# Softmax maximum subtraction moved from GpSimd tensor ops to GpSimd-issued accumulating DMAs, with new semaphores, schedule entries and a negated maximum

A Trainium2 kernel in raw Bass, reviewed for correctness before it was run.

## The reference

~~~python
import numpy as np
import jax
import jax.numpy as jnp
def _softmax(x, axis=-1):
    return jax.nn.softmax(x, axis=axis)
def _gelu(x):
    return jax.nn.gelu(x, approximate=True)
def _silu(x):
    return jax.nn.silu(x)
def _sigmoid(x):
    return jax.nn.sigmoid(x)
def _layernorm(x, axis=-1, eps=1e-05):
    m = jnp.mean(x, axis=axis, keepdims=True)
    v = jnp.var(x, axis=axis, keepdims=True)
    return (x - m) / jnp.sqrt(v + eps)
def _scatter_add(tgt, idx, src, axis=0):
    return tgt.at[idx].add(src)
def _segment_sum(src, seg, n):
    return jax.ops.segment_sum(src, seg, n)
kernel_name = 'mk_conv_preact_d2_conv_nhwc384_r4_81de7d'
def setup_inputs(seed: int=0):
    np.random.seed(seed)
    _w = jnp.asarray
    def _rec_inputs():
        import jax
        import jax.numpy as jnp
        _gk = jax.random.key(seed)
        x = -0.0001476 + 0.9999 * jax.random.normal(jax.random.fold_in(_gk, 1), (32, 56, 56, 96), jnp.float32)
        return x
    x = _rec_inputs()
    def _L0_conv_setup():
        import jax, jax.numpy as jnp
        import numpy as np
        B, H, W, C = (32, 56, 56, 96)
        HEADS, K, PAD, STRIDE = (12, 3, 1, 2)
        KK = K * K
        key = jax.random.key(seed)
        ks = jax.random.split(key, 5)
        x = jax.random.normal(ks[0], (B, H, W, C), jnp.float32)
        W_v = jax.random.normal(ks[1], (C, C), jnp.float32) / np.float32(np.sqrt(C))
        W_a = jax.random.normal(ks[2], (C, KK * KK * HEADS), jnp.float32) / np.float32(np.sqrt(C))
        b_a = jnp.zeros((KK * KK * HEADS,), jnp.float32)
        W_o = jax.random.normal(ks[3], (C, C), jnp.float32) / np.float32(np.sqrt(C))
        b_o = jnp.zeros((C,), jnp.float32)
        return {'x': x, 'W_v': W_v, 'W_a': W_a, 'b_a': b_a, 'W_o': W_o, 'b_o': b_o}
    _L0_conv_all = _L0_conv_setup()
    _L0_conv_in = {k: v for k, v in _L0_conv_all.items() if k in ('W_v', 'W_a', 'b_a', 'W_o', 'b_o')}
    del _L0_conv_all
    def _L1_conv_setup():
        import jax, jax.numpy as jnp
        import numpy as np
        from jax import lax
        key = jax.random.key(seed)
        k1, k2 = jax.random.split(key)
        x = jax.random.normal(k1, (16, 28, 28, 96), dtype=jnp.float32)
        w = jax.random.normal(k2, (3, 3, 96, 1), dtype=jnp.float32)
        return {'x': x, 'w': w}
    _L1_conv_all = _L1_conv_setup()
    _L1_conv_in = {k: v for k, v in _L1_conv_all.items() if k in ('w',)}
    del _L1_conv_all
    return {'x': x, 'L0_conv_W_v': _L0_conv_in['W_v'], 'L0_conv_W_a': _L0_conv_in['W_a'], 'L0_conv_b_a': _L0_conv_in['b_a'], 'L0_conv_W_o': _L0_conv_in['W_o'], 'L0_conv_b_o': _L0_conv_in['b_o'], 'L1_conv_w': _L1_conv_in['w']}
def reference(x, L0_conv_W_v, L0_conv_W_a, L0_conv_b_a, L0_conv_W_o, L0_conv_b_o, L1_conv_w):
    import jax
    import jax.numpy as jnp
    def _L0_conv_ref(x, W_v, W_a, b_a, W_o, b_o):
        import jax, jax.numpy as jnp
        import numpy as np
        B, H, W, C = (32, 56, 56, 96)
        HEADS, K, PAD, STRIDE = (12, 3, 1, 2)
        KK = K * K
        b, hh, ww, c = x.shape
        hd = c // HEADS
        h, w = (-(-hh // STRIDE), -(-ww // STRIDE))
        scale = hd ** (-0.5)
        ii = (jnp.arange(h) * STRIDE)[:, None] + jnp.arange(K)
        jj = (jnp.arange(w) * STRIDE)[:, None] + jnp.arange(K)
        v = x @ W_v
        v_pad = jnp.pad(v, ((0, 0), (PAD, PAD), (PAD, PAD), (0, 0)))
        v_patch = v_pad[:, ii[:, :, None, None], jj[None, None, :, :], :]
        v_un = v_patch.transpose(0, 1, 3, 2, 4, 5).reshape(b, h * w, KK, HEADS, hd).transpose(0, 3, 1, 2, 4)
        x_pool = x.reshape(b, h, STRIDE, w, STRIDE, c).mean(axis=(2, 4))
        a = x_pool @ W_a + b_a
        a = a.reshape(b, h * w, HEADS, KK, KK).transpose(0, 2, 1, 3, 4)
        a = jax.nn.softmax(a * scale, axis=-1)
        out = jnp.einsum('bnpqk,bnpkd->bnpqd', a, v_un)
        out = out.transpose(0, 2, 3, 1, 4).reshape(b, h, w, K, K, c).transpose(0, 1, 3, 2, 4, 5)
        folded = jnp.zeros((b, hh + 2 * PAD, ww + 2 * PAD, c), x.dtype)
        folded = folded.at[:, ii[:, :, None, None], jj[None, None, :, :], :].add(out)
        y = folded[:, PAD:PAD + hh, PAD:PAD + ww, :]
        return y @ W_o + b_o
    def _L1_conv_ref(x, w):
        import jax, jax.numpy as jnp
        import numpy as np
        from jax import lax
        kh, kw, C, mult = w.shape
        w_clip = jnp.clip(w, -1.0, 1.0)
        binary_kernel = w_clip + lax.stop_gradient(jnp.sign(w_clip) - w_clip)
        k = binary_kernel.reshape(kh, kw, 1, C * mult)
        out = lax.conv_general_dilated(x, k, window_strides=(1, 1), padding='SAME', rhs_dilation=(1, 1), dimension_numbers=('NHWC', 'HWIO', 'NHWC'), feature_group_count=C)
        return out
    def _gn(v, G=32, eps=1e-05):
        B_, H_, W_, C_ = v.shape
        g = v.reshape(B_, H_, W_, G, C_ // G)
        m = jnp.mean(g, axis=(1, 2, 4), keepdims=True)
        s = jnp.var(g, axis=(1, 2, 4), keepdims=True)
        return ((g - m) / jnp.sqrt(s + eps)).reshape(v.shape)
    def _ln_c(v, eps=1e-06):
        m = jnp.mean(v, axis=-1, keepdims=True)
        s = jnp.var(v, axis=-1, keepdims=True)
        return (v - m) / jnp.sqrt(s + eps)
    def _ln_t(v, eps=1e-05):
        m = jnp.mean(v, axis=-1, keepdims=True)
        s = jnp.var(v, axis=-1, keepdims=True)
        return (v - m) / jnp.sqrt(s + eps)
    def _to_tokens(v):
        B_, H_, W_, C_ = v.shape
        return v.reshape(B_, H_ * W_, C_)
    def _from_tokens(t, like):
        return t.reshape(like.shape)
    x = x + _L0_conv_ref(_gn(x), L0_conv_W_v, L0_conv_W_a, L0_conv_b_a, L0_conv_W_o, L0_conv_b_o)
    x = x + _L1_conv_ref(_gn(x), L1_conv_w)
    return x
_drawn_inputs = setup_inputs
def setup_inputs(seed=0):
    import zlib
    import numpy as np
    out = dict(_drawn_inputs(seed))
    spreads = {'L0_conv_b_a': (0.0, 0.58), 'L0_conv_b_o': (0.0, 0.1)}
    factors = {}
    for name, (base, spread) in spreads.items():
        noise = np.random.default_rng([zlib.crc32(name.encode()), seed]).standard_normal(out[name].shape)
        drawn = base * np.exp(spread * noise) if base else spread * noise
        out[name] = jnp.asarray(drawn.astype(out[name].dtype))
    for name, factor in factors.items():
        out[name] = (out[name] * factor).astype(out[name].dtype)
    return out
~~~

## The kernel before

This version passed the check below.

~~~python
import concourse.bass as bass
from concourse import mybir
from contextlib import ExitStack
BATCH, SIDE, CH = 32, 56, 96
HEADS, DIM, TAPS = 12, 8, 3
GROUP = 3
WIN = SIDE // 2
GRID = WIN + 1
PIX = SIDE * SIDE
PAD_P = SIDE + 2
PAD_V = SIDE + 3
TP, TT = 112, PIX // 112
HALF = WIN // 2
UNIT = HALF * WIN
ROWS = (HALF + 1, HALF)
PIX0 = (0, SIDE // 2 - 1)
PIXN = (SIDE // 2 + 2, SIDE // 2 + 1)
V_ROWS = 2 * (HALF - 1) + 5
KK = TAPS * TAPS
QN = KK * HEADS
PN = TAPS * HEADS
SCALE = float(DIM) ** -0.5
AXIS = {
    0: [(0, [(0, 1, 0)]), (1, [(0, 1, 1)]), (2, [(0, 1, 2)])],
    1: [(0, [(0, 2, 0)]), (1, [(0, 2, 1)]), (2, [(0, 2, 2), (1, 0, 0)]), (3, [(1, 0, 1)]), (4, [(1, 0, 2)])],
}
CLASSES = [(1, 1), (1, 0), (0, 1), (0, 0)]
TERMS = [(c, rv, cv, [(r, cols[0], TAPS if len(cols) == 2 else cols[0][1]) for r in rows])
         for c, (pr, pc) in enumerate(CLASSES) for rv, rows in AXIS[pr] for cv, cols in AXIS[pc]]
SLOTS = len(TERMS) // 2
LAST = [max(n for n, t in enumerate(TERMS) if t[0] == c) // 2 for c in range(4)]
BODY = 2 * SLOTS
LAG = 3
PRODUCTS = 4
V_CUTS = ((0, 8, 16, 23, 30), (0, 8, 15, 22, 29))
PARTS = 2
STACKED = PARTS * (TAPS + 1) * HEADS
SELS = TAPS + 1
PART_UP = 4096.0
V, LOG, IN, OUT, GA, GB = "values", "logits", "in", "out", "mean", "variance"
MAX, SUM, INV = "maximum", "sum", "inverse"
SUB, MUL, LOW = "less the maximum", "times the inverse", "second part"
EXP, UP, HIGH = "exponential", "scaled up", "first part"
AT = {
    "not pre": (0, 3, 8, 9, 10, 14, 15, 16, 22, 28, 33, 39, 46, 51, 54),
    V: ((27, 30, 33, 33), (62, 63, 65, 67)),
    LOG: ((19, 19, 21, 21, 21, 22, 22, 23, 23), (39, 39, 42, 43, 48, 48, 48, 51, 53)),
    IN: (5, 7, 7, 8, 9, 10, 10),
    OUT: (55, 56, 56, 57, 59, 59, 60),
    GA: (13, 5),
    GB: (17, 10),
    "gn scale": (15, 9),
    "squares": (13, 7),
    "pooled": (9, 34),
    "pool normed": (17, 37),
    MAX: ((24, 24, 27, 27), (56, 57, 57, 58)),
    SUB: ((26, 27, 28, 29, 30, 30, 32, 33, 34), (58, 59, 59, 62, 64, 64, 64, 65, 66)),
    EXP: ((33, 36, 37), (64, 65, 67)),
    SUM: ((36, 37, 38, 39), (70, 71, 73, 73)),
    INV: ((41, 43), (74, 75)),
    UP: ((42,), (76,)),
    MUL: ((44, 44, 45, 46, 47, 47, 48, 48, 49), (75, 76, 77, 78, 78, 79, 82, 83, 84)),
    HIGH: ((47, 48, 49), (81, 83, 86)),
    LOW: ((48, 49, 51, 51, 52, 52, 53, 54, 54), (81, 81, 84, 84, 85, 87, 88, 88, 88)),
    "normed": (18, 33),
    "start x1": 4,
    "start acc": 1,
    "rimmed": 10,
    "centred": (12, 14, 15),
    "taps": (14, 17, 18, 18, 19, 20, 20, 21, 25, 29, 30, 31, 32, 34, 35, 45, 48, 48, 48, 50, 50, 52, 53, 53),
}
PRE = [g for g in range(BODY)
       if TERMS[2 * (g % SLOTS)][0] == TERMS[2 * (g % SLOTS) + 1][0] and g not in AT["not pre"]]
CUTS = (0, 19, 38, SIDE)
TAP_N = 3 * (KK - 1)
assert len(AT["taps"]) == TAP_N
def pieces(*kinds):
    return sorted([(at % BODY, at // BODY, kind, h, n) for kind in kinds for h in range(2)
                   for n, at in enumerate(AT[kind][h])], key=lambda p: p[0])
USES = sorted(pieces(V, LOG) + [(at, 0, kind, g, 0) for kind in (GA, GB) for g, at in enumerate(AT[kind])]
              + [(at, 0, kind, 0, n) for kind in (IN, OUT) for n, at in enumerate(AT[kind])], key=lambda p: p[0])
assert len(USES) % 2 == 0
SOFT = pieces(MAX, SUM, INV)
FINE = pieces(SUB, MUL, LOW)
SMOOTH = pieces(EXP, UP, HIGH)
def done(listed, home, *what):
    n = next(n for n, p in enumerate(listed) if p[2:] == what)
    return upto(len(listed), home + listed[n][1], n + 1)
def upto(per_body, i, n):
    return (i + 1) * per_body + n
def build_program(nc, x, W_v, W_a, b_a, W_o, b_o, w_conv, ident, group, select, out):
    F32, F16 = mybir.dt.float32, mybir.dt.float16
    ALU, ACT, AX = mybir.AluOpType, mybir.ActivationFunctionType, mybir.AxisListType
    ctx = ExitStack()
    with ctx:
        def sb(name, shape, dt=F32):
            return ctx.enter_context(nc.sbuf_tensor(name, shape, dt))
        def sem(name):
            return ctx.enter_context(nc.semaphore(name))
        idn = sb("idn", [TP, TP])
        grp = sb("grp", [CH, CH])
        sel = sb("sel", [STACKED, SELS, CH], F16)
        wv = sb("wv", [CH, CH])
        wo = sb("wo", [CH, CH])
        wa = sb("wa", [CH, KK, KK, HEADS])
        ba = sb("ba", [QN, KK])
        bo = sb("bo", [CH, 1])
        wc = sb("wc", [CH, KK])
        sg = sb("sg", [CH, KK])
        sg2 = sb("sg2", [CH, KK])
        half_neg = sb("half_neg", [CH, 1])
        eps = sb("eps", [CH, 1])
        quarter = sb("quarter", [CH, 1])
        one = sb("one", [CH, 1])
        centre = sb("centre", [CH, 3])
        tok_in = sb("tok_in", [TP, TT, CH])
        tok_out = sb("tok_out", [TP, 2, 4, CH])
        X0 = sb("X0", [CH, PIX])
        XN = sb("XN", [CH, PIXN[0], SIDE])
        X1 = sb("X1", [CH, SIDE, SIDE])
        ACC = sb("ACC", [CH, SIDE, SIDE])
        XP = sb("XP", [CH, PAD_P, PAD_P])
        VAL = [sb(f"VAL{h}", [CH, V_ROWS, PAD_V]) for h in range(2)]
        pc = sb("pc", [CH, PIXN[0], WIN])
        pooled = sb("pooled", [CH, ROWS[0], WIN])
        att = [sb(f"att{h}", [QN, KK, ROWS[h] * WIN]) for h in range(2)]
        top = [sb(f"top{h}", [QN, ROWS[h] * WIN]) for h in range(2)]
        parts = [sb(f"part{p}", [QN, KK, ROWS[0], GRID], F16) for p in range(PARTS)]
        stack = [sb(f"stack{h}", [STACKED, TAPS, KK, HALF + 1, GRID], F16) for h in range(2)]
        prod = sb("prod", [CH, PRODUCTS, 2, UNIT])
        sums = sb("sums", [CH, 2, 7])
        squares = sb("squares", [CH, 2, 2])
        spill = sb("spill", [CH, 7])
        nmean = sb("nmean", [CH, 2])
        gvar = sb("gvar", [CH, 2])
        gve = sb("gve", [CH, 2])
        rstd = sb("rstd", [CH, 2])
        rstd_4 = sb("rstd_4", [CH, 1])
        shift = sb("shift", [CH, 2])
        bc = [ctx.enter_context(nc.psum_tensor(f"bc{b}", [128, 2, 512], F32)) for b in range(2)]
        acc = [ctx.enter_context(nc.psum_tensor(f"acc{b}", [128, 512], F32)) for b in range(2)]
        side = [ctx.enter_context(nc.psum_tensor(f"side{b}", [128, 512], F32)) for b in range(2)]
        weights_in = sem("weights_in")
        weights_up = sem("weights_up")
        pads_zero = sem("pads_zero")
        rims_zero = sem("rims_zero")
        bcast_full = sem("bcast_full")
        prod_ready = sem("prod_ready")
        summed = sem("summed")
        y_added = sem("y_added")
        side_full = sem("side_full")
        side_read = sem("side_read")
        xn_ready = sem("xn_ready")
        pool_step = sem("pool_step")
        pool_normed = sem("pool_normed")
        soft_step = sem("soft_step")
        fine_step = sem("fine_step")
        smooth_step = sem("smooth_step")
        pre_added = sem("pre_added")
        stacked = [sem(f"stacked{h}") for h in range(2)]
        gn_square = sem("gn_square")
        gn_scale = sem("gn_scale")
        acc_init = sem("acc_init")
        x1_init = sem("x1_init")
        xp_ready = sem("xp_ready")
        centred = sem("centred")
        tapped = sem("tapped")
        x_in = sem("x_in")
        y_out = [sem(f"y_out{b}") for b in range(2)]
        N_W = 8 + KK
        N_PADS = 4 + 2 + PARTS
        RESTACK = 16 * 4 * PARTS * TAPS // 2
        x_v = x.rearrange("b h w c -> b (h w) c").rearrange("b (p t) c -> b p t c", t=TT)
        out_v = out.rearrange("b h w c -> b (h w) c").rearrange("b (p t) c -> b p t c", t=TT)
        X0t = X0[:, :].rearrange("c (p t) -> c t p", t=TT)
        ACCf = ACC[:, :, :].rearrange("c h w -> c (h w)")
        ACCt = ACCf.rearrange("c (p t) -> c t p", t=TT)
        X0i = X0[:, :].rearrange("c (h w) -> c h w", w=SIDE)
        wa_in = X1[:, :, :].rearrange("c h w -> c (h w)")[:, 0:KK * QN]
        sel_in = ACCf[0:STACKED, 0:SELS * CH].rearrange("r (s c) -> r s c", c=CH)
        def a4(h):
            return att[h][:, :, :].rearrange("r k (i j) -> r k i j", j=WIN)
        def use_on(use, s1, s2, cv):
            _, late, kind, which, _ = use
            if kind == OUT or (kind in (GA, GB) and which == 1):
                return cv
            return s2 if late else s1
        def chunks(kind, g):
            return 1 if g else (7 if kind == GA else 2)
        def store_no(i, k):
            return 16 * ((4 - k % 2) * (i - 1) + k // 2 + 1)
        def until(eng, sm, value):
            if not isinstance(value, int) or value > 0:
                eng.wait_ge(sm, value)
        def skip(eng, sm, n=1):
            eng.drain().then_inc(sm, n)
        def steps(eng, body):
            body(-1, True, False, False)
            body(0, True, True, False)
            with eng.Fori(1, BATCH - 1) as i:
                body(i, True, True, True)
            body(BATCH - 1, False, True, True)
            body(BATCH, False, False, True)
        block = ctx.enter_context(nc.Block())
        @block.sync
        def _(sp):
            for dst, src in ((idn[:, :], ident), (grp[:, :], group), (wv[:, :], W_v), (wo[:, :], W_o),
                             (bo[:, :], b_o.rearrange("(c o) -> c o", o=1)),
                             (wa_in, W_a)):
                sp.dma_start(dst, src).then_inc(weights_in, 16)
            sp.dma_start(sel_in, select).then_inc(weights_in, 16)
            ba_v = b_a.rearrange("(n q k) -> q n k", n=HEADS, q=KK)
            for q in range(KK):
                sp.dma_start(ba[q * HEADS:(q + 1) * HEADS, :], ba_v[q]).then_inc(weights_in, 16)
            sp.dma_start(wc[:, :], w_conv).then_inc(weights_in, 16)
            for b in range(2):
                sp.sem_inc(y_out[b], 16)
            def restack(home, h):
                for p, (sm, listed, last) in enumerate(((smooth_step, SMOOTH, (HIGH, h, 2)),
                                                        (fine_step, FINE, (LOW, h, KK - 1)))):
                    until(sp, sm, done(listed, home, *last))
                    for q in range(TAPS):
                        sp.dma_start(stack[h][p * PN:(p + 1) * PN, q, :, 0:ROWS[h], :],
                                     parts[p][q * PN:(q + 1) * PN, :, 0:ROWS[h], :]).then_inc(stacked[h], 16)
                        row = PARTS * PN + p * HEADS
                        n = ROWS[h] * GRID - 1
                        sp.dma_start(
                            stack[h][row:row + HEADS, q].rearrange("r (a b) i j -> r a b (i j)", b=TAPS)[:, :, 2, 0:n],
                            parts[p][q * PN:q * PN + HEADS].rearrange("r (a b) i j -> r a b (i j)", b=TAPS)[:, :, 0, 1:n + 1],
                        ).then_inc(stacked[h], 16)
            def body(i, s1, s2, cv):
                if s1:
                    until(sp, side_full, done(USES, i - 1, IN, 0, 6))
                    sp.dma_start(tok_in[:, :, :], x_v[i + 1]).then_inc(x_in, 16)
                if not s2 and not cv:
                    sp.wait_ge(rims_zero, 2)
                if s2:
                    restack(i - 1, 1)
                if s1:
                    restack(i, 0)
            steps(sp, body)
            for b in range(2):
                sp.wait_ge(y_out[b], store_no(BATCH + 1, b))
        @block.gpsimd
        def _(pool):
            nc.gpsimd.memset(half_neg[:, :], -0.5).then_inc(pads_zero, 1)
            nc.gpsimd.memset(quarter[:, :], 0.25).then_inc(pads_zero, 1)
            nc.gpsimd.memset(one[:, :], 1.0).then_inc(pads_zero, 1)
            nc.gpsimd.memset(eps[:, :], 1e-5).then_inc(pads_zero, 1)
            for h in range(2):
                nc.gpsimd.memset(VAL[h][:, :, :], 0.0).then_inc(pads_zero, 1)
            for p in range(PARTS):
                nc.gpsimd.memset(parts[p][:, :, :, :], 0.0).then_inc(pads_zero, 1)
            pool.wait_ge(pads_zero, N_PADS)
            pool.wait_ge(weights_up, 8)
            def pooling(i, h):
                n = 0 if h == 0 else 2
                until(pool, side_read, done(USES, i, IN, 0, 6))
                until(pool, pool_step, upto(4, i, n))
                r0 = 2 * (HALF if h else 0)
                nr = 2 * min(ROWS[h], WIN)
                xv = X0i[:, r0:r0 + nr, :].rearrange("c r (w two) -> c r w two", two=2)
                nc.gpsimd.tensor_tensor(pc[:, 0:nr, :], xv[:, :, :, 0], xv[:, :, :, 1],
                                        ALU.add).then_inc(pool_step, 1)
                until(pool, pool_step, upto(4, i, n + 1))
                until(pool, side_full, done(USES, i if h else i - 1, LOG, 1 - h, KK - 1))
                pv = pc[:, 0:nr, :].rearrange("c (r two) w -> c r two w", two=2)
                nc.gpsimd.tensor_tensor(pooled[:, 0:ROWS[h], :], pv[:, :, 0, :], pv[:, :, 1, :],
                                        ALU.add).then_inc(pool_step, 1)
            def fine(home, what, h, k):
                if what == SUB:
                    if k == 0:
                        until(pool, soft_step, done(SOFT, home, MAX, h, 3))
                    nc.gpsimd.tensor_tensor(att[h][:, k, :], att[h][:, k, :], top[h][:, :],
                                            ALU.subtract).then_inc(fine_step, 1)
                elif what == MUL:
                    if k == 0:
                        until(pool, smooth_step, done(SMOOTH, home, UP, h, 0))
                    nc.gpsimd.tensor_tensor(att[h][:, k, :], att[h][:, k, :], top[h][:, :],
                                            ALU.mult).then_inc(fine_step, 1)
                else:
                    until(pool, smooth_step, done(SMOOTH, home, HIGH, h, k // 3))
                    low, high = (parts[p][:, k, 0:ROWS[h], 0:WIN] for p in (1, 0))
                    nc.gpsimd.tensor_tensor(low, a4(h)[:, k], high,
                                            ALU.subtract).then_inc(fine_step, 1)
            def pre_add(i, g):
                until(pool, prod_ready, upto(BODY, i, g + 1))
                p = prod[:, g % PRODUCTS, :, :]
                nc.gpsimd.tensor_tensor(p[:, 0, :], p[:, 0, :], p[:, 1, :], ALU.add).then_inc(pre_added, 1)
            def norm_scale(i, g):
                n = 0 if g else 6
                c = slice(g, g + 1)
                until(pool, side_read, done(USES, i, GB, g, 0))
                nc.gpsimd.tensor_tensor(gve[:, c], eps[:, :], gvar[:, c], ALU.subtract).then_inc(gn_scale, 1)
                until(pool, gn_scale, upto(10, i, n + 1))
                nc.gpsimd.tensor_tensor(rstd[:, c], gve[:, c], half_neg[:, :], ALU.pow).then_inc(gn_scale, 1)
                until(pool, gn_scale, upto(10, i, n + 2))
                nc.gpsimd.tensor_tensor(shift[:, c], nmean[:, c], rstd[:, c], ALU.mult).then_inc(gn_scale, 1)
                if g:
                    s = sg[:, KK // 2:KK // 2 + 1]
                    nc.gpsimd.tensor_tensor(centre[:, 0:1], s, rstd[:, c], ALU.mult).then_inc(gn_scale, 1)
                    until(pool, gn_scale, upto(10, i, n + 4))
                    nc.gpsimd.tensor_tensor(centre[:, 1:2], centre[:, 0:1], one[:, :], ALU.add).then_inc(gn_scale, 1)
                    nc.gpsimd.tensor_tensor(centre[:, 2:3], s, shift[:, c], ALU.mult).then_inc(gn_scale, 1)
                else:
                    nc.gpsimd.tensor_tensor(rstd_4[:, :], rstd[:, c], quarter[:, :], ALU.mult).then_inc(gn_scale, 1)
            def body(i, s1, s2, cv):
                for g in range(BODY):
                    h, s = divmod(g, SLOTS)
                    if g in PRE:
                        if s2:
                            pre_add(i, g)
                        elif g == PRE[0]:
                            skip(pool, pre_added, len(PRE))
                    for at, late, *what in FINE:
                        if at == g:
                            if s2 if late else s1:
                                fine(i - late, *what)
                            else:
                                skip(pool, fine_step)
                    for at, do, sm, n, which in ((AT["gn scale"][1], lambda: norm_scale(i, 1), gn_scale, 6, cv),
                                                 (AT["gn scale"][0], lambda: norm_scale(i, 0), gn_scale, 4, s1),
                                                 (AT["pooled"][0], lambda: pooling(i, 0), pool_step, 2, s1),
                                                 (AT["pooled"][1], lambda: pooling(i, 1), pool_step, 2, s1)):
                        if at == g:
                            if which:
                                do()
                            else:
                                skip(pool, sm, n)
            steps(pool, body)
        @block.scalar
        def _(act):
            act.wait_ge(weights_in, 16 * N_W)
            def read_use(i, n, late, kind, which, k):
                bank = side[n % 2]
                until(act, side_full, upto(len(USES), i, n + 1))
                if kind == V:
                    h = which
                    r0, r1 = V_CUTS[h][k], V_CUTS[h][k + 1]
                    if k == 0:
                        until(act, prod_ready, upto(BODY, i - late, BODY if h else SLOTS))
                    top_row = 1 - h
                    ins = nc.scalar.activation(
                        VAL[h][:, top_row + r0:top_row + r1, 1:1 + SIDE],
                        bank[0:CH, 0:(r1 - r0) * SIDE].rearrange("c (r w) -> c r w", w=SIDE), ACT.Identity)
                elif kind == LOG:
                    h, cols = which, ROWS[which] * WIN
                    until(act, fine_step, done(FINE, i - 1, LOW, h, k))
                    ins = nc.scalar.activation(att[h][:, k, :], bank[0:QN, 0:cols],
                                               ACT.Identity, bias=ba[:, k:k + 1])
                elif kind == IN:
                    if k == 0:
                        until(act, x1_init, upto(1, i, 1))
                        until(act, pool_step, upto(4, i, 0))
                    ins = nc.scalar.activation(X0t[:, 4 * k:4 * k + 4, :],
                                               bank[0:CH, 0:4 * TP].rearrange("c (t p) -> c t p", t=4), ACT.Identity,
                                               accum_out=sums[:, 0, k:k + 1])
                elif kind == OUT:
                    act.wait_ge(y_out[k % 2], store_no(i, k))
                    ins = nc.scalar.activation(tok_out[:, k % 2, :, :],
                                               bank[0:TP, 0:4 * CH].rearrange("p (t c) -> p t c", t=4), ACT.Identity)
                else:
                    g = which
                    n_in = chunks(kind, g)
                    ins = nc.scalar.activation(spill[:, 0:n_in], bank[0:CH, 0:n_in], ACT.Identity,
                                               accum_out=(nmean if kind == GA else gvar)[:, g:g + 1])
                ins.then_inc(side_read, 1)
            def store(i, k):
                until(act, side_read, done(USES, i, OUT, 0, k))
                act.dma_start(out_v[i - 1, :, 4 * k:4 * k + 4, :], tok_out[:, k % 2, :, :]).then_inc(y_out[k % 2], 16)
            def smooth(home, what, h, n):
                if what == EXP:
                    a = att[h][:, 3 * n:3 * n + 3, :]
                    until(act, fine_step, done(FINE, home, SUB, h, 3 * n + 2))
                    ins = nc.scalar.activation(a, a, ACT.Exp, scale=SCALE)
                elif what == UP:
                    until(act, soft_step, done(SOFT, home, INV, h, 1))
                    ins = nc.scalar.activation(top[h][:, :], top[h][:, :], ACT.Identity, scale=PART_UP)
                else:
                    until(act, fine_step, done(FINE, home, MUL, h, 3 * n + 2))
                    if n == 0:
                        until(act, stacked[1 - h], RESTACK * (home + 1 + h))
                        until(act, bcast_full, upto(BODY, home, BODY if h else SLOTS))
                    ins = nc.scalar.activation(parts[0][:, 3 * n:3 * n + 3, 0:ROWS[h], 0:WIN], a4(h)[:, 3 * n:3 * n + 3],
                                               ACT.Identity)
                ins.then_inc(smooth_step, 1)
            def normed(i, h):
                if h == 0:
                    until(act, gn_scale, upto(10, i, 10))
                until(act, side_read, done(USES, i if h else i - 1, V, 1 - h, 3))
                rows = slice(PIX0[h], PIX0[h] + PIXN[h])
                nc.scalar.activation(XN[:, 0:PIXN[h], :], X0i[:, rows, :], ACT.Identity,
                                     bias=shift[:, 0:1], scale=rstd[:, 0:1]).then_inc(xn_ready, 1)
            def pool_norm(i, h):
                until(act, gn_scale, upto(10, i, 10))
                until(act, pool_step, upto(4, i, 2 * h + 2))
                p = pooled[:, 0:ROWS[h], :]
                nc.scalar.activation(p, p, ACT.Identity, bias=shift[:, 0:1],
                                     scale=rstd_4[:, :]).then_inc(pool_normed, 1)
            def start_acc(i):
                until(act, y_added, upto(8, i, 0))
                nc.scalar.activation(ACC[:, :, :], X1[:, :, :], ACT.Identity,
                                     accum_out=sums[:, 1, 0:1]).then_inc(acc_init, 1)
            def square_1(i):
                until(act, side_read, done(USES, i, GA, 1, 0))
                until(act, tapped, upto(TAP_N, i, 0))
                nc.scalar.activation(XP[:, 1:1 + SIDE, 1:1 + SIDE], ACC[:, :, :], ACT.Square, bias=nmean[:, 1:2],
                                     accum_out=squares[:, 1, 0:1]).then_inc(gn_square, 1)
            def square_0(i, n):
                if n == 0:
                    until(act, side_read, done(USES, i, GA, 0, 0))
                    until(act, side_read, done(USES, i - 1, V, 1, 3))
                else:
                    until(act, gn_square, upto(3, i, 2))
                rows = slice(n * WIN, (n + 1) * WIN)
                nc.scalar.activation(XN[:, 0:WIN, :], X0i[:, rows, :], ACT.Square, bias=nmean[:, 0:1],
                                     accum_out=squares[:, 0, n:n + 1]).then_inc(gn_square, 1)
            def start_x1(i):
                until(act, acc_init, upto(1, i, 1))
                until(act, side_read, done(USES, i - 1, IN, 0, 6))
                nc.scalar.activation(X1[:, :, :], X0i, ACT.Identity, bias=bo[:, 0:1]).then_inc(x1_init, 1)
            def rimmed(i):
                until(act, gn_scale, upto(10, i, 3))
                nc.scalar.activation(XP[:, 1:1 + SIDE, 1:1 + SIDE], ACC[:, :, :], ACT.Identity,
                                     bias=shift[:, 1:2], scale=rstd[:, 1:2]).then_inc(xp_ready, 1)
            def centre_tap(i, part):
                until(act, gn_scale, upto(10, i, 6))
                until(act, xp_ready, upto(1, i, 1))
                a = ACC[:, CUTS[part]:CUTS[part + 1], :]
                nc.scalar.activation(a, a, ACT.Identity, bias=centre[:, 2:3], scale=centre[:, 1:2]).then_inc(centred, 1)
            def body(i, s1, s2, cv):
                more = [(at, smooth, (i - late, *what), smooth_step, s2 if late else s1) for at, late, *what in SMOOTH]
                more += [(AT["squares"][0], square_0, (i, n), gn_square, s1) for n in range(2)]
                more += [(AT["start acc"], start_acc, (i,), acc_init, cv), (AT["start x1"], start_x1, (i,), x1_init, s2),
                        (AT["squares"][1], square_1, (i,), gn_square, cv),
                         *((at, centre_tap, (i, n), centred, cv) for n, at in enumerate(AT["centred"])),
                         (AT["rimmed"], rimmed, (i,), xp_ready, cv),
                         *((AT["pool normed"][h], pool_norm, (i, h), pool_normed, s1) for h in range(2))]
                more += [(AT["normed"][h], normed, (i, h), xn_ready, s1) for h in range(2)]
                for g in range(BODY):
                    if g == AT[V][0][0] and not s2 and not cv:
                        act.wait_ge(pads_zero, N_PADS)
                    for n, use in enumerate(USES):
                        if use[0] == g:
                            if use_on(use, s1, s2, cv):
                                read_use(i, n, *use[1:])
                            else:
                                skip(act, side_read)
                            if use[2] == OUT and cv:
                                store(i, use[4])
                    for at, do, what, sm, on in more:
                        if at == g:
                            if on:
                                do(*what)
                            else:
                                skip(act, sm)
            steps(act, body)
        @block.vector
        def _(dve):
            dve.wait_ge(weights_in, 16 * N_W)
            nc.vector.tensor_copy(wa[:, :, :, :], wa_in.rearrange("c (n q k) -> c k q n", n=HEADS, q=KK)).then_inc(
                weights_up, 1)
            nc.vector.tensor_copy(sel[:, :, :], sel_in).then_inc(weights_up, 1)
            nc.vector.tensor_scalar(wc[:, :], wc[:, :], -1.0, 1.0, ALU.max, ALU.min).then_inc(weights_up, 1)
            dve.wait_ge(weights_up, 3)
            nc.vector.tensor_scalar(sg[:, :], wc[:, :], 0.0, None, ALU.is_gt).then_inc(weights_up, 1)
            nc.vector.tensor_scalar(sg2[:, :], wc[:, :], 0.0, None, ALU.is_lt).then_inc(weights_up, 1)
            dve.wait_ge(weights_up, 5)
            nc.vector.tensor_tensor(sg[:, :], sg[:, :], sg2[:, :], ALU.subtract).then_inc(weights_up, 1)
            dve.wait_ge(weights_up, 6)
            nc.vector.tensor_tensor(sg[:, :], sg[:, :], wc[:, :], ALU.subtract).then_inc(weights_up, 1)
            dve.wait_ge(weights_up, 7)
            nc.vector.tensor_tensor(sg[:, :], sg[:, :], wc[:, :], ALU.add).then_inc(weights_up, 1)
            for h in range(2):
                nc.vector.memset(stack[h][:, :, :, :, :], 0.0).then_inc(rims_zero, 1)
            nc.vector.memset(XP[:, :, :], 0.0).then_inc(rims_zero, 1)
            dve.wait_ge(weights_up, 8)
            def product(i, g):
                h, s = divmod(g, SLOTS)
                if s == 0:
                    until(dve, side_read, done(USES, i - 1, V, h, 3))
                (_, r0, c0, _), (_, r1, c1, _) = TERMS[2 * s:2 * s + 2]
                v0 = VAL[h][:, r0:r0 + 2 * HALF - 1:2, c0:c0 + 2 * WIN - 1:2]
                v = bass.AP(v0.tensor, v0.offset, [v0.ap[0], [(r1 - r0) * PAD_V + c1 - c0, 2], *v0.ap[1:]])
                until(dve, bcast_full, upto(BODY, i, g + 1))
                until(dve, summed, upto(BODY, i, g + 1 - PRODUCTS))
                b = bc[g % 2][0:CH, :, 0:UNIT].rearrange("c a (i j) -> c a i j", j=WIN)
                nc.vector.tensor_tensor(prod[:, g % PRODUCTS, :, :].rearrange("c a (i j) -> c a i j", j=WIN),
                                        b, v, ALU.mult).then_inc(prod_ready, 1)
            def add_class(i, h, c):
                until(dve, summed, upto(BODY, i, h * SLOTS + LAST[c] + 1))
                if h == 0 and c == 0:
                    until(dve, x1_init, upto(1, i, 1))
                pr, pq = CLASSES[c]
                r0 = 2 * HALF * h + pr
                xv = X1[:, r0:r0 + 2 * HALF - 1:2, pq:pq + 2 * WIN - 1:2]
                nc.vector.tensor_tensor(xv, acc[c % 2][0:CH, 0:UNIT].rearrange("c (i j) -> c i j", j=WIN), xv,
                                        ALU.add).then_inc(y_added, 1)
            def soft(home, what, h, n):
                w = ROWS[h] * WIN
                c = slice(n * w // 4, (n + 1) * w // 4)
                by_window = att[h][:, :, :].rearrange("r k n -> r n k")
                if what == MAX:
                    if n == 0:
                        until(dve, side_read, done(USES, home, LOG, h, KK - 1))
                        until(dve, fine_step, done(FINE, home - 1, MUL, h, KK - 1))
                    ins = nc.vector.tensor_reduce(top[h][:, c], by_window[:, c, :], AX.X, ALU.max)
                elif what == SUM:
                    if n == 0:
                        until(dve, smooth_step, done(SMOOTH, home, EXP, h, 2))
                    ins = nc.vector.tensor_reduce(top[h][:, c], by_window[:, c, :], AX.X, ALU.add)
                else:
                    c = slice(n * w // 2, (n + 1) * w // 2)
                    until(dve, soft_step, done(SOFT, home, SUM, h, 2 * n + 1))
                    ins = nc.vector.reciprocal(top[h][:, c], top[h][:, c])
                ins.then_inc(soft_step, 1)
            def tap(i, n):
                t, part = divmod(n, 3)
                t += t >= KK // 2
                ty, tx = divmod(t, TAPS)
                r0, r1 = CUTS[part], CUTS[part + 1]
                if n == 0:
                    until(dve, xp_ready, upto(1, i, 1))
                if n < 3:
                    until(dve, centred, upto(3, i, n + 1))
                else:
                    until(dve, tapped, upto(TAP_N, i, n - 2))
                a = ACC[:, r0:r1, :]
                nc.vector.scalar_tensor_tensor(a, XP[:, r0 + ty:r1 + ty, tx:tx + SIDE], sg[:, t:t + 1], a,
                                               ALU.mult, ALU.add).then_inc(tapped, 1)
            add_at = {min(LAST[c] + LAG + 1, SLOTS - 1): c for c in range(3)}
            def body(i, s1, s2, cv):
                plan = [(at, soft, (i - late, *what), soft_step, s2 if late else s1) for at, late, *what in SOFT]
                plan += [(at, tap, (i, n), tapped, cv) for n, at in enumerate(AT["taps"])]
                for g in range(BODY):
                    h, s = divmod(g, SLOTS)
                    if s2:
                        product(i, g)
                    elif s == 0 and s1:
                        skip(dve, prod_ready, SLOTS)
                        skip(dve, y_added, 4)
                    if s2 and s in add_at:
                        add_class(i, h, add_at[s])
                    if s == LAG - 1 and (s2 if h else cv):
                        add_class(i if h else i - 1, 1 - h, 3)
                    for at, do, what, sm, on in plan:
                        if at == g:
                            if on:
                                do(*what)
                            else:
                                skip(dve, sm)
            steps(dve, body)
        @block.tensor
        def _(pe):
            pe.wait_ge(weights_in, 16 * N_W)
            pe.wait_ge(weights_up, 2)
            def fill_use(i, n, late, kind, which, k):
                bank = side[n % 2]
                until(pe, side_read, upto(len(USES), i, n - 1))
                if kind == V:
                    h = which
                    r0, r1 = V_CUTS[h][k], V_CUTS[h][k + 1]
                    if k == 0:
                        until(pe, xn_ready, upto(2, i - late, h + 1))
                    last = nc.tensor.matmul(bank[0:CH, 0:(r1 - r0) * SIDE], wv[:, :], XN[:, r0:r1, :],
                                            start=True, stop=True)
                elif kind == LOG:
                    h = which
                    if k == 0:
                        until(pe, pool_normed, upto(2, i, h + 1))
                    last = nc.tensor.matmul(bank[0:QN, 0:ROWS[h] * WIN], wa[:, k, :, :],
                                            pooled[:, 0:ROWS[h], :], start=True, stop=True)
                elif kind == IN:
                    if k == 0:
                        until(pe, x_in, 16 * (i + 2))
                    for t in range(4):
                        last = nc.tensor.transpose(bank[0:CH, t * TP:(t + 1) * TP], tok_in[:, 4 * k + t, :], idn[:, :])
                elif kind == OUT:
                    if k == 0:
                        until(pe, tapped, upto(TAP_N, i, TAP_N))
                    for t in range(4):
                        last = nc.tensor.transpose(bank[0:TP, t * CH:(t + 1) * CH], ACCt[:, 4 * k + t, :],
                                                   idn[0:CH, 0:CH])
                else:
                    g = which
                    if kind == GB:
                        until(pe, gn_square, upto(3, i, 1 if g else 3))
                    elif g:
                        until(pe, acc_init, upto(1, i, 1))
                    else:
                        until(pe, side_read, done(USES, i, IN, 0, 6))
                    src = (sums if kind == GA else squares)[:, g, 0:chunks(kind, g)]
                    last = nc.tensor.matmul(bank[0:CH, 0:chunks(kind, g)], grp[:, :], src, start=True, stop=True)
                last.then_inc(side_full, 1)
            def broadcast(i, g):
                h, s = divmod(g, SLOTS)
                if s == 0:
                    until(pe, stacked[h], RESTACK * (i + 1))
                until(pe, prod_ready, upto(BODY, i, g - 1))
                for a in range(2):
                    _, _, _, who = TERMS[2 * s + a]
                    for n, ((si, qi, ki), (sj, qj, kj), which) in enumerate(who):
                        last = nc.tensor.matmul(
                            bc[g % 2][0:CH, a, 0:UNIT], sel[:, which, :],
                            stack[h][:, qi, ki * TAPS + kj, si:si + HALF, sj:sj + WIN],
                            start=(n == 0), stop=(n == len(who) - 1))
                last.then_inc(bcast_full, 1)
            def add_up(i, g):
                h, s = divmod(g, SLOTS)
                if g in PRE:
                    until(pe, pre_added, upto(len(PRE), i, PRE.index(g) + 1))
                else:
                    until(pe, prod_ready, upto(BODY, i, g + 1))
                for a in range(1 if g in PRE else 2):
                    t = 2 * s + a
                    c = TERMS[t][0]
                    first = t == 0 or TERMS[t - 1][0] != c
                    if first:
                        until(pe, y_added, upto(8, i, 4 * h + c - 1))
                    last = nc.tensor.matmul(acc[c % 2][0:CH, 0:UNIT], wo[:, :], prod[:, g % PRODUCTS, a, :],
                                            start=first, stop=s == LAST[c] and (
                                                g in PRE or t == 2 * s + 1 or TERMS[t + 1][0] != c))
                last.then_inc(summed, 1)
            def body(i, s1, s2, cv):
                for g in range(BODY):
                    h, s = divmod(g, SLOTS)
                    if s2:
                        broadcast(i, g)
                        if g >= LAG:
                            add_up(i, g - LAG)
                    elif s1 and s == 0:
                        skip(pe, bcast_full, SLOTS)
                        skip(pe, summed, SLOTS)
                    if g < LAG and cv:
                        add_up(i - 1, BODY + g - LAG)
                    for n, use in enumerate(USES):
                        if use[0] == g:
                            if use_on(use, s1, s2, cv):
                                fill_use(i, n, *use[1:])
                            else:
                                skip(pe, side_full)
            steps(pe, body)
_INS = ["x", "L0_conv_W_v", "L0_conv_W_a", "L0_conv_b_a", "L0_conv_W_o", "L0_conv_b_o", "L1_conv_w"]
def kernel(**inputs):
    import numpy as np
    from concourse import bacc
    from concourse.bass_utils import run_bass_kernel_spmd
    ident = np.eye(TP, dtype=np.float32)
    chan = np.arange(CH)
    group = np.where(chan[:, None] // GROUP == chan[None, :] // GROUP, np.float32(-1.0 / (GROUP * PIX)), np.float32(0.0))
    row = np.arange(STACKED)
    shifted = row >= PARTS * PN
    head = row % HEADS == chan[:, None] // DIM
    column = np.where(shifted, TAPS, row // HEADS % TAPS)
    fed = [column == q for q in range(TAPS)] + [(column == TAPS - 1) | shifted]
    select = np.ascontiguousarray((np.stack(fed)[:, None, :] & head[None]).transpose(2, 0, 1)) * np.float32(1 / PART_UP)
    nc = bacc.Bacc("TRN2", target_bir_lowering=False, num_devices=1)
    arrays, args = {}, []
    for name in _INS:
        arrays["in_" + name] = np.ascontiguousarray(inputs[name])
    arrays["in_L1_conv_w"] = np.ascontiguousarray(np.asarray(inputs["L1_conv_w"]).reshape(KK, CH).T)
    arrays["ident"], arrays["group"], arrays["select"] = ident, group, select
    for name, a in arrays.items():
        args.append(nc.dram_tensor(name, a.shape, mybir.dt.from_np(a.dtype), kind="ExternalInput").ap())
    args.append(nc.dram_tensor("out", (BATCH, SIDE, SIDE, CH), mybir.dt.float32, kind="ExternalOutput").ap())
    build_program(nc, *args)
    r = run_bass_kernel_spmd(nc, [arrays], core_ids=[0])
    return r.results[0]["out"]
~~~

## The change

The change takes the eighteen per-tap subtractions of the row maximum off the GpSimd compute path. The Vector engine now writes the negated maximum into `top[h]`. Six accumulating DMAs per image, three for each half, add it into `att[h]`, each covering three taps by broadcasting `top[h]`. The exponentials wait on a per-half semaphore `subbed[h]`, so each third can start as soon as its own part has been shifted.

~~~diff
--- before.py
+++ after.py
@@ -53,9 +53,9 @@
     "squares": (13, 7),
     "pooled": (9, 34),
     "pool normed": (17, 37),
     MAX: ((24, 24, 27, 27), (56, 57, 57, 58)),
-    SUB: ((26, 27, 28, 29, 30, 30, 32, 33, 34), (58, 59, 59, 62, 64, 64, 64, 65, 66)),
+    SUB: ((26, 27, 28), (58, 59, 59)),
     EXP: ((33, 36, 37), (64, 65, 67)),
     SUM: ((36, 37, 38, 39), (70, 71, 73, 73)),
     INV: ((41, 43), (74, 75)),
     UP: ((42,), (76,)),
@@ -80,9 +80,10 @@
 USES = sorted(pieces(V, LOG) + [(at, 0, kind, g, 0) for kind in (GA, GB) for g, at in enumerate(AT[kind])]
               + [(at, 0, kind, 0, n) for kind in (IN, OUT) for n, at in enumerate(AT[kind])], key=lambda p: p[0])
 assert len(USES) % 2 == 0
 SOFT = pieces(MAX, SUM, INV)
-FINE = pieces(SUB, MUL, LOW)
+SUBS = pieces(SUB)
+FINE = pieces(MUL, LOW)
 SMOOTH = pieces(EXP, UP, HIGH)
 def done(listed, home, *what):
     n = next(n for n, p in enumerate(listed) if p[2:] == what)
     return upto(len(listed), home + listed[n][1], n + 1)
@@ -155,8 +156,9 @@
         pool_normed = sem("pool_normed")
         soft_step = sem("soft_step")
         fine_step = sem("fine_step")
         smooth_step = sem("smooth_step")
+        subbed = [sem(f"subbed{h}") for h in range(2)]
         pre_added = sem("pre_added")
         stacked = [sem(f"stacked{h}") for h in range(2)]
         gn_square = sem("gn_square")
         gn_scale = sem("gn_scale")
@@ -267,14 +269,9 @@
                 pv = pc[:, 0:nr, :].rearrange("c (r two) w -> c r two w", two=2)
                 nc.gpsimd.tensor_tensor(pooled[:, 0:ROWS[h], :], pv[:, :, 0, :], pv[:, :, 1, :],
                                         ALU.add).then_inc(pool_step, 1)
             def fine(home, what, h, k):
-                if what == SUB:
-                    if k == 0:
-                        until(pool, soft_step, done(SOFT, home, MAX, h, 3))
-                    nc.gpsimd.tensor_tensor(att[h][:, k, :], att[h][:, k, :], top[h][:, :],
-                                            ALU.subtract).then_inc(fine_step, 1)
-                elif what == MUL:
+                if what == MUL:
                     if k == 0:
                         until(pool, smooth_step, done(SMOOTH, home, UP, h, 0))
                     nc.gpsimd.tensor_tensor(att[h][:, k, :], att[h][:, k, :], top[h][:, :],
                                             ALU.mult).then_inc(fine_step, 1)
@@ -282,8 +279,14 @@
                     until(pool, smooth_step, done(SMOOTH, home, HIGH, h, k // 3))
                     low, high = (parts[p][:, k, 0:ROWS[h], 0:WIN] for p in (1, 0))
                     nc.gpsimd.tensor_tensor(low, a4(h)[:, k], high,
                                             ALU.subtract).then_inc(fine_step, 1)
+            def subtract(home, h, n):
+                if n == 0:
+                    until(pool, soft_step, done(SOFT, home, MAX, h, 3))
+                a, t = att[h][:, 3 * n:3 * n + 3, :], top[h][:, :]
+                t3 = bass.AP(t.tensor, t.offset, [t.ap[0], [0, 3], t.ap[1]])
+                nc.gpsimd.dma_start(a, t3, accum_op=ALU.add).then_inc(subbed[h], 16)
             def pre_add(i, g):
                 until(pool, prod_ready, upto(BODY, i, g + 1))
                 p = prod[:, g % PRODUCTS, :, :]
                 nc.gpsimd.tensor_tensor(p[:, 0, :], p[:, 0, :], p[:, 1, :], ALU.add).then_inc(pre_added, 1)
@@ -311,8 +314,14 @@
                         if s2:
                             pre_add(i, g)
                         elif g == PRE[0]:
                             skip(pool, pre_added, len(PRE))
+                    for at, late, _, h, n in SUBS:
+                        if at == g:
+                            if s2 if late else s1:
+                                subtract(i - late, h, n)
+                            else:
+                                pool.sem_inc(subbed[h], 16)
                     for at, late, *what in FINE:
                         if at == g:
                             if s2 if late else s1:
                                 fine(i - late, *what)
@@ -370,9 +379,10 @@
                 act.dma_start(out_v[i - 1, :, 4 * k:4 * k + 4, :], tok_out[:, k % 2, :, :]).then_inc(y_out[k % 2], 16)
             def smooth(home, what, h, n):
                 if what == EXP:
                     a = att[h][:, 3 * n:3 * n + 3, :]
-                    until(act, fine_step, done(FINE, home, SUB, h, 3 * n + 2))
+                    late = AT[SUB][h][n] // BODY
+                    until(act, subbed[h], upto(48, home + late, 16 * (n + 1)))
                     ins = nc.scalar.activation(a, a, ACT.Exp, scale=SCALE)
                 elif what == UP:
                     until(act, soft_step, done(SOFT, home, INV, h, 1))
                     ins = nc.scalar.activation(top[h][:, :], top[h][:, :], ACT.Identity, scale=PART_UP)
@@ -503,9 +513,9 @@
                 if what == MAX:
                     if n == 0:
                         until(dve, side_read, done(USES, home, LOG, h, KK - 1))
                         until(dve, fine_step, done(FINE, home - 1, MUL, h, KK - 1))
-                    ins = nc.vector.tensor_reduce(top[h][:, c], by_window[:, c, :], AX.X, ALU.max)
+                    ins = nc.vector.tensor_reduce(top[h][:, c], by_window[:, c, :], AX.X, ALU.max, negate=True)
                 elif what == SUM:
                     if n == 0:
                         until(dve, smooth_step, done(SMOOTH, home, EXP, h, 2))
                     ins = nc.vector.tensor_reduce(top[h][:, c], by_window[:, c, :], AX.X, ALU.add)
~~~

## The check

The check is the build for the chip, then a run in the instruction-level simulator with its race detector on. The run must end, and the outputs must be finite and agree with the reference within bounds. The ways it can end:

A. it passes
B. a data race: two accesses to the same memory (SBUF, PSUM or DRAM) that nothing orders, a PSUM bank conflict among them
C. a semaphore race: a wait that different increments can meet, or an increment or clear that is not ordered with a wait and can change what the wait sees
D. deadlock or hang: instructions wait on each other for ever, whether the build finds the cycle, the simulator stops, or the run times out
E. NaN or inf turns up in an output or on the way
F. wrong values: finite, but they differ from the reference by more than the check allows
G. a read of memory that was never written or still holds another tile's data, or an access out of bounds
H. the build refuses the kernel: no space, an operand or instruction that the hardware rules do not allow, or a check of the builder such as low-precision accumulation
I. the chip stops the program with an error

## The review, before the run

**Schedule constants.** `TERMS` has 25+15+15+9 = 64 entries, so `SLOTS` = 32 and `BODY` = 64. Every new `SUB` position (26, 27, 28 and 58, 59, 59) is below 64, so `late` is 0. `EXP` for half 1 (64, 65, 67) runs one body later, with `home = i - 1`.

**Totals on `subbed[h]`.** Each body adds 3×16 = 48 per half, through DMAs or `pool.sem_inc(subbed[h], 16)`. The wait is `upto(48, home + late, 16 * (n + 1))`. For home −1 that gives 16, 32, 48, and each later image adds 48. The totals match over the two head bodies, the `Fori` and the two tail bodies.

**Skip increments.** They occur only in bodies 31 and 32. Pool has by then done `MUL` of the last image, which waits on `UP`, which follows `EXP`. No earlier wait is open and all real DMAs have landed.

**Intermediate waits on `subbed[h]` (least trusted).**
- `subtract` waits on `soft_step` only at `n == 0`. Nothing waits on `subbed[h]` between the three `dma_start(a, t3, accum_op=ALU.add)` calls.
- In body −1 there is no `pre_add` and no `FINE` work at 26–28, so the three are issued back to back. Each writes 108×3×420×4 ≈ 544 KB, about 3 µs including fixed cost, so all three are in flight together.
- `EXP` n=0 waits for base+16 and n=1 for base+32, while all three DMAs add to the same semaphore. The DMA page of the Trainium skill says a DMA's 16 counts come from engines that finish independently. It also says that with two DMAs in flight on one semaphore, a wait for 16·(k+1) can pass before DMA k has landed.
- Base+16 can therefore be met by, say, 10 counts of DMA 0 and 6 of DMA 1, or by DMA 1 alone. `EXP` n=0 would then rewrite `att[h][:, 0:3, :]` while DMA 0 is still adding to it.
- Only the wait for base+48 is unambiguous. Being issued from one queue does not order completions.
- The rest of the kernel avoids this pattern. `weights_in` and `stacked[h]` are waited on at full totals. `x_in` has one load in flight. `y_out` is split by parity so that each semaphore has one store in flight.

**`att[h]` before the DMA.** ACT writes the logits, `MAX` waits for `side_read` of tap 8, and Pool waits for `soft_step` of `MAX` quarter 3. Earlier `LOW` reads are ordered because each `LOG` read waits on `fine_step`. Safe.

**`top[h]`.** The DMAs read it. `SUM` overwrites it only after `EXP` h,2, which needs base+48, so all three reads are done. `MAX` of the next image waits for the last `MUL`. Safe.

**DMA against DMA.** The three destinations are disjoint tap ranges. Only the source repeats, through step 0. Safe.

**`FINE` renumbering.** `FINE` drops to `MUL` and `LOW`, 36 pieces per body. `done(FINE, ...)` uses `len(listed)` and skips still add one per piece, so `LOG`, `HIGH`, `MAX` and `restack` waits stay consistent.

**Deadlock.** The first `SUB` positions, 26 and 58, are unchanged and wait on the same `MAX` steps. Later pieces only move earlier. Pool no longer needs anything new from ACT. Safe.

**Operands.** Accumulating DMAs must come from GpSimd, and these do. Both sides are fp32 in SBUF, and the shapes [108, 3, 420] and [108, 3, 392] match. The loop variable `h` in `SUBS` shadows the outer `h`, which is not used afterwards. `negate=True` and an SBUF-to-SBUF accumulate are new to this kernel, so a small build risk remains.

**Numerics.** Adding −max equals subtracting max. Nothing is read before it is written.

The open suspicion is the partial waits on a semaphore with three DMAs outstanding. No line closes it, and a race detector that does not assume DMA completion order should object at `EXP` n=0.

Chances: A 23%, B 9%, C 58%, D 1%, E 1%, F 2%, G 1%, H 4%, I 1%.

Forecast: C

## The result

The version failed with a semaphore race.

~~~text
SemaphoreRace: Activation (I-1084) waits for semaphore $116 subbed0 >= 16, which can be met by Pool (I-236) (incremented it to 16) and also by Pool (I-238) (incremented it to 48): on hardware the wait may pass after either.
~~~

## The repair

A later version passed the same check. Against the failing version:

~~~diff
--- before.py
+++ after.py
@@ -157,7 +157,8 @@
         soft_step = sem("soft_step")
         fine_step = sem("fine_step")
         smooth_step = sem("smooth_step")
-        subbed = [sem(f"subbed{h}") for h in range(2)]
+        max_seen = sem("max_seen")
+        subbed = [[sem(f"subbed{h}{n}") for n in range(3)] for h in range(2)]
         pre_added = sem("pre_added")
         stacked = [sem(f"stacked{h}") for h in range(2)]
         gn_square = sem("gn_square")
@@ -283,9 +284,10 @@
             def subtract(home, h, n):
                 if n == 0:
                     until(pool, soft_step, done(SOFT, home, MAX, h, 3))
+                    pool.sem_inc(max_seen, 1)
                 a, t = att[h][:, 3 * n:3 * n + 3, :], top[h][:, :]
                 t3 = bass.AP(t.tensor, t.offset, [t.ap[0], [0, 3], t.ap[1]])
-                nc.gpsimd.dma_start(a, t3, accum_op=ALU.add).then_inc(subbed[h], 16)
+                nc.gpsimd.dma_start(a, t3, accum_op=ALU.add).then_inc(subbed[h][n], 16)
             def pre_add(i, g):
                 until(pool, prod_ready, upto(BODY, i, g + 1))
                 p = prod[:, g % PRODUCTS, :, :]
@@ -319,8 +321,6 @@
                         if at == g:
                             if s2 if late else s1:
                                 subtract(i - late, h, n)
-                            else:
-                                pool.sem_inc(subbed[h], 16)
                     for at, late, *what in FINE:
                         if at == g:
                             if s2 if late else s1:
@@ -380,8 +380,7 @@
             def smooth(home, what, h, n):
                 if what == EXP:
                     a = att[h][:, 3 * n:3 * n + 3, :]
-                    late = AT[SUB][h][n] // BODY
-                    until(act, subbed[h], upto(48, home + late, 16 * (n + 1)))
+                    until(act, subbed[h][n], upto(16, home, 16))
                     ins = nc.scalar.activation(a, a, ACT.Exp, scale=SCALE)
                 elif what == UP:
                     until(act, soft_step, done(SOFT, home, INV, h, 1))
~~~

## Which parts matter

Each of these was run through the same check:

- only the part of the repair at lines 322 to 323 (from `else:`) of the failing version: failed with a semaphore race, as before

## Why

**The fault.** In the failing version all three accumulating DMAs of a half raise one semaphore: `nc.gpsimd.dma_start(a, t3, accum_op=ALU.add).then_inc(subbed[h], 16)`. The first two of the three exponentials of a half then wait for partial totals of it: `until(act, subbed[h], upto(48, home + late, 16 * (n + 1)))`.

**The first image.** The first image's half 0 is handled in body −1, where `s1` is true and the `SUB` pieces stand at 26, 27 and 28. `subtract` waits for `soft_step` only at `n == 0`, and nothing on Pool waits for `subbed[0]` between the three DMAs. In program order they take the semaphore to 16, 32 and 48.

`late` is 26 // 64 = 0, and `upto(48, -1, 16)` = 0·48 + 16 = 16. That is `EXP` n = 0, the waiter I-1084 with `subbed0 >= 16`. The increment to 16 (I-236) is therefore the first DMA and the increment to 48 (I-238) the third. Their completions are unordered, so any of the three can supply the count. The same reasoning applies to the wait for 32 of `EXP` n = 1; only the wait for 48 needs all three. Later images add 48 to each value, and half 1 repeats the pattern on its own semaphore.

**What the wait protects.** `EXP` n = 0 reads and rewrites `att[h][:, 0:3, :]`, which the first DMA reads, adds to and writes. If counts of the later DMAs fill part of the 16, the exponential and the first DMA's accumulate are unordered. The message is the semaphore side of that missing order.

**What removes it.** Three lines act together:
- the nested list `subbed = [[sem(f"subbed{h}{n}") for n in range(3)] for h in range(2)]`;
- the increment `.then_inc(subbed[h][n], 16)`;
- the wait `until(act, subbed[h][n], upto(16, home, 16))`.

Each semaphore now counts one DMA per image. The wait is 16 for home −1, 32 for home 0, and so on.

The next DMA on the same semaphore cannot be issued before the wait is over. It waits for the next `MAX`, which waits for the `LOG` reads, which wait for `LOW` of the previous image. `LOW` follows `HIGH`, `MUL`, `UP`, `INV`, `SUM` and so `EXP`. One DMA per semaphore is in flight, and 16 counts can come only from it. This is a cure, not a silencing.

**What does not remove it.** Dropping `else: pool.sem_inc(subbed[h], 16)` alone failed with a semaphore race, as before. Those increments occur only in bodies 31 and 32, after every `EXP` wait has been met, and nothing waits for the values they give. Once `subbed[h]` is a list the line would need an index or removal. Whether an indexed version passes was not run.

**Not settled.** The repair also adds `pool.sem_inc(max_seen, 1)` after the `soft_step` wait, and no printed line waits for `max_seen`. It cannot distinguish one DMA's completion from another's, so it does not explain the cure of the reported race. Whether the check needs it for something else is unknown: the repair without it was not run. Waiting for the full 48 before all three `EXP` pieces would also remove the ambiguity, at the cost of overlap; not run.

## On a chip

Yes, it could do harm: the Trainium skill's page "DMA: Bandwidth & Descriptors" says two DMAs in flight on one semaphore can fill each other's count, and reports stale data seen on trn2 from this. Here `EXP` could exponentiate unshifted logits, or the late accumulate could overwrite its result. How often it would happen depends on timing that nothing shown measures.

## The review in hindsight

The review named the cause and the letter. The deciding step was to look for anything between the three DMAs that waits on the semaphore: "Nothing waits on `subbed[h]` between the three" calls, followed by the point that base+16 can be met by a mix of DMA 0 and DMA 1 "or by DMA 1 alone". The tool named the third DMA as the alternative, which is the same ambiguity with another pair.

It also compared the new pattern with the kernel's other DMA semaphores and saw that those are waited on at full totals or hold one transfer in flight. That made the partial waits stand out although the totals of 48 per body balanced.

It placed the skip increments in bodies 31 and 32 and cleared them. The run that removed only those lines still failed with a semaphore race, so they are not its sole cause; that run does not by itself show them harmless.

One statement is firmer than its support: "all three are in flight together" rests on an estimated 3 µs per DMA. The fault needs only that no line orders their completions, which the review also says.

## What to carry to other kernels

When compute steps that signal one count at a time become DMAs, check every wait that lies below the total of all DMAs that may be outstanding on that semaphore; balanced totals do not make partial waits safe. Issuing DMAs in order from one queue does not order their completions. Where a wait must tell one DMA's completion from another's, give each DMA in flight its own semaphore, and check that the next DMA on that semaphore is issued only after the wait on the previous one is over.
